# A change to a kernel

A Trainium2 kernel in raw Bass. Each change is traced through the code before it is run; then its result is given, and at the end why.

## The inputs

The reference program's inputs, by name, type and shape:

~~~text
L0_attn_x: float32 [1, 4096, 256]
L0_attn_w_in_local: float32 [768, 256]
L0_attn_b_in_local: float32 [768]
L0_attn_w_out_local: float32 [256, 256]
L0_attn_b_out_local: float32 [256]
L0_attn_w_in_global: float32 [768, 256]
L0_attn_b_in_global: float32 [768]
L0_attn_w_out_global: float32 [256, 256]
L0_attn_b_out_global: float32 [256]
L0_ffn_gate_weight: float32 [32, 256]
L0_ffn_e_score_correction_bias: float32 [32]
L0_ffn_experts_gate_up: float32 [32, 256, 256]
L0_ffn_experts_down: float32 [32, 256, 128]
L0_ffn_shared_gate_w: float32 [256, 256]
L0_ffn_shared_up_w: float32 [256, 256]
L0_ffn_shared_down_w: float32 [256, 256]
~~~

## The kernel

This version passes the check below. Parts that the changes do not touch are left out, as marked.

~~~python
from contextlib import ExitStack
import numpy as np
import concourse.bass as bass
from concourse import mybir
# ... lines 5 to 10 stand in the diff
P = 128
D = 256
KC = D // P
T = 4096
NT = T // P
E = 32
I = 128
SI = 256
TOPK = 6
# ... lines 20 to 24 left out
SEG = 64
NSEG = T // SEG
HL, HDL = 8, 32
# ... lines 28 to 34 stand in the diff
MAGIC = 0x5F3759DF
FILLER, CHOSEN = -3.0e38, 3.0e38
def positive(eng, sem, value):
    if isinstance(value, int) and value <= 0:
        return
    eng.wait_ge(sem, value)
def by_pairs(eng, n, body):
    body(0, 0)
    body(1, 1)
    with eng.Fori(1, n // 2) as pair:
# ... lines 45 to 60 left out
class Steps:
    def __init__(self, eng, sem):
        self.eng, self.sem, self.base, self.n = eng, sem, 0, 0
    def rebase(self, base):
        self.base, self.n = base, 0
    def did(self, ins):
        ins.then_inc(self.sem, 1)
        self.n += 1
    def sync(self):
        self.eng.wait_ge(self.sem, self.base + self.n)
# ... lines 71 to 73 left out
def build(nc, x_in, gate_t, gate_bias, wgu_in, wdn_in, wsg_in, wsu_in, wsd_in,
          wi_l, bi_l, wo_l, bo_l, wi_g, bi_g, wo_g, bo_g, out):
    ctx = ExitStack()
    with ctx:
        def sb(name, shape, dt=F32):
            return ctx.enter_context(nc.sbuf_tensor(name, shape, dt))
        def sem(name):
            return ctx.enter_context(nc.semaphore(name))
        rows_dram = nc.dram_tensor("dispatch_rows", [E * CAP, ROW], F32).ap()
# ... lines 83 to 85 left out
        wdn = sb("wdn", [P, E * D])
# ... lines 87 to 97 left out
        ident = sb("ident", [P, P])
        ones = sb("ones", [P, P])
        before = sb("before", [P, P])
# ... lines 101 to 103 left out
        iota_e = sb("iota_e", [P, E])
# ... lines 105 to 134 left out
        base = sb("base", [P, E])
        idx = sb("idx", [P, 4, 8], I32)
        tbl = sb("tbl", [P, 6, E])
        tcol = sb("tcol", [P, 12])
        etab = sb("etab", [P, 2 * P])
# ... lines 140 to 153 stand in the diff
        two_sums = [yb[:, 2 * j:2 * j + 2, :] for j in range(2)]
        third_sum = [red[:], sg[:].rearrange("p j i -> p (j i)")]
        xn = yb
# ... lines 157 to 159 left out
        def pair_rows(p):
# ... lines 161 to 165 left out
            return blk[:, 2 * (p % 2):2 * (p % 2) + 2, 0:D]
        ssg = sb("ssg", [P, 2, SI])
        hsh = sb("hsh", [P, 2, SI])
        diag = ssg[:].rearrange("p j (a b) -> p (j a) b", a=2)
        flat = ans[:].rearrange("p j n -> p (j n)")
# ... lines 171 to 180 stand in the diff
            "p (j c i) -> p j c i", j=2, c=KC)
        at = [0]
        def share(*shape):
            n = int(np.prod(shape))
            v = flat[:, at[0]:at[0] + n]
# ... lines 186 to 190 left out
        kt = sb("kt", [P, 2, 2 * P])[:]
# ... lines 192 to 209 left out
        vv = sb("vv", [P, 2, D])
# ... lines 211 to 213 left out
        prob = sb("prob", [P, HL, SEG])
# ... lines 215 to 223 left out
        ps = ctx.enter_context(nc.psum_tensor("ps", [P, 8, 512], F32))
# ... lines 225 to 236 left out
        class RouteSems:
            def __init__(self, n):
                s = lambda name: sem(f"{name}_{n}")
# ... lines 240 to 248 left out
                self.rx = s("rt_rx")
                self.slots = s("rt_slots")
                self.take = s("rt_take")
                self.scat = [s(f"rt_scat{q}") for q in range(4)]
                if n == 0:
                    self.sh_gu = s("sh_gu")
                    self.sh_sg = s("sh_sg")
# ... lines 256 to 263 stand in the diff
                s = lambda name: sem(f"{name}_{n}")
                self.cnt = s("tb_diag")
# ... lines 266 to 274 stand in the diff
                self.sg = s("ex_sg")
                self.h = s("ex_h")
                self.d = s("ex_d")
                self.y = s("ex_y")
                self.take = s("ex_take")
                self.scat = [s(f"ex_scat{q}") for q in range(ANSWERS)]
        class CombineSems:
            def __init__(self, n):
                s = lambda name: sem(f"{name}_{n}")
                self.ans = [[s(f"cb_ans{part}_{j}") for j in range(2)] for part in range(2)]
# ... lines 285 to 359 left out
        def load_experts(sp, p):
# ... lines 361 to 363 left out
            for k in range(2):
                sp.dma_start(rows_dram[bass.ds(p * (2 * CAP) + k * CAP, P), :], padt[:]).then_inc(padded, 16)
# ... lines 366 to 370 left out
        def sp_route(sp, s, more=None):
# ... lines 372 to 382 left out
            with sp.Fori(1, NT // 2) as p:
                pair(p)
        def sp_experts(sp, r, s):
            sp.wait_ge(s.tab, 1)
            for q in range(4):
# ... lines 388 to 408 stand in the diff
                sp.dma_start(sums_of[j][0], ans_v[i][:, 0:4 * D]).then_inc(s.ans[0][j], 16)
                positive(sp, s.own, i - 2)
                sp.dma_start(sums_of[j][1], ans_v[i][:, 4 * D:]).then_inc(s.ans[1][j], 16)
# ... lines 412 to 421 left out
        def sp_combine(sp, x, s):
# ... lines 423 to 428 left out
            def load_answers(i):
                j = i % 2
                for k, (a, b) in enumerate(PARTS):
# ... lines 432 to 434 left out
            for q in range(ANSWERS):
                sp.wait_ge(x.scat[q], 16 * (NB // ANSWERS))
            for i in range(NT):
# ... lines 438 to 445 stand in the diff
                    sp.wait_ge(s.gu, p + 1)
                    load_pair(p + 2)
                if i % 2 and i >= 5:
# ... lines 449 to 452 left out
        def make_consts(pool):
            st = Steps(pool, pstep)
            st.did(pool.memset(ones[:], 1.0))
# ... lines 456 to 479 left out
        def pool_route_fours(pool, s):
            def pair(p, q0):
                pool.wait_ge(s.slots, p + 1)
                pool.wait_ge(s.rx, p + 1)
                pool.sem_inc(s.take, 1)
                for m in range(2 * TOPK):
                    if m == 4 and pair_exists(p + 2) and not (isinstance(p, int) and p == 0):
                        pool.wait_ge(s.xn, p * 2 + 6)
                        pool.sem_inc(s.take, 1)
                    if m == 8 and pair_exists(p + 1):
                        pool.wait_ge(s.sel, p + 2)
                        pool.sem_inc(s.take, 1)
                    q, k = q0 + m // TOPK, m % TOPK
                    pool.indirect_dma_start(
                        out=rows_dram, out_offset=bass.IndirectOffsetOnAxis(ap=idx[:, q, k:k + 1], axis=0),
                        in_=rows[:, q, :], in_offset=None).then_inc(s.scat[q], 16)
            pairs_by_two(pool, lambda p, k: pair(p, 2 * k), NT // 2)
        def pool_route_paced(pool, s):
            def step_of(i, k):
                return ((a_s, i + 1), (a_o, i), (a_qk, i + 3), (a_out, i), (a_v, i + 2), (a_pt, i + 1))[k]
            def pair(p, q0):
                pool.wait_ge(s.slots, p + 1)
                pool.wait_ge(s.rx, p + 1)
                pool.sem_inc(s.take, 1)
                for t in range(2):
                    i = p * 2 + (6 + t)
                    for k in range(TOPK):
                        if exists(i):
                            event, value = step_of(i, k)
                            if not isinstance(value, int) or value <= NT:
                                pool.wait_ge(event, value)
                                pool.sem_inc(s.take, 1)
                        q = q0 + t
                        pool.indirect_dma_start(
                            out=rows_dram, out_offset=bass.IndirectOffsetOnAxis(ap=idx[:, q, k:k + 1], axis=0),
                            in_=rows[:, q, :], in_offset=None).then_inc(s.scat[q], 16)
            with pool.Fori(0, 6) as g:
                pair(g * 2, 0)
                pair(g * 2 + 1, 2)
# ... lines 519 to 532 stand in the diff
                pool.wait_ge(s.ans[1][i % 3], 16 * (i // 3 + 1))
                pool.tensor_tensor(two[:, 0:D], two[:, 0:D], two[:, D:], ALU.add).then_inc(s.pair, 1)
        def pool_combine(pool, s):
            def body(i, j):
                for k, sums in enumerate((two_sums[j][:, 0, :], two_sums[j][:, 1, :], third_sum[j])):
                    pool.wait_ge(s.red, i * 2 + (1 if k < 2 else 2))
                    if k:
                        pool.wait_ge(s.part, i * 3 + k)
                    pool.sem_inc(ppassed, 1)
                    pool.tensor_tensor(xtile(i), xtile(i), sums, ALU.add).then_inc(s.part, 1)
# ... lines 543 to 549 left out
        def mm(out_, lhs, rhs, start=True, stop=True):
            return nc.tensor.matmul(out_, lhs, rhs, start=start, stop=stop)
        def pe_route_t(pe, s, i, q, bank=RT):
            pe.wait_ge(s.xn, i + 1)
# ... lines 554 to 557 left out
            m.then_inc(s.xt, 1)
# ... lines 559 to 566 left out
        def pe_route_rk(pe, s, p, bank):
# ... lines 568 to 571 left out
            mm(rk(2, 1), ones[:], sel[:, 1, :], start=False).then_inc(s.rk, 1)
# ... lines 573 to 588 left out
        def pe_route(pe, s):
# ... lines 590 to 600 left out
            def body(p, k):
                if isinstance(p, int) and p == 0:
                    pe_route_rk(pe, s, p, VO)
                    pe_shared_gu(pe, s, 1, 1)
                    transposed(1, 1 - k)
                    for t in range(2):
                        pe_shared_dn(pe, s, t, t)
                    gate_up(1)
                    pe.wait_ge(s.rkr, 1)
                    pe_route_rk(pe, s, 1, VO)
                    return
                transposed(p + 1, 1 - k)
                if not (isinstance(p, int) and p == 1):
                    pe.wait_ge(s.rkr, p)
                    pe_route_rk(pe, s, p, VO)
                for t in range(2):
                    pe_shared_dn(pe, s, p * 2 + t, t)
                gate_up(p + 1)
# ... lines 619 to 624 left out
            pairs_by_two(pe, body, NT // 2)
        def pe_table(pe, s):
            pe.wait_ge(s.cnt, 1)
            for k in range(4):
                m = mm(ps[:, 0, k * P:(k + 1) * P], ones[:], diag[:, k, :])
# ... lines 630 to 636 stand in the diff
            return first + 16 * (n // LOADS + 1) if isinstance(n, int) else n * per + (first + 16 - per * b)
        def pe_experts(pe, s):
# ... lines 639 to 672 stand in the diff
            for n in range(8):
                step(n, n, m=0)
            with pe.Fori(1, NB // 8 - 1) as g:
                for q in range(8):
                    step(g * 8 + q, q)
            for n in range(NB - 8, NB + 2):
                step(n, n % 8, m=0)
        def pe_combine(pe, s):
            def gate_up(p):
# ... lines 682 to 691 left out
                m.then_inc(s.gu, 1)
            def down(i):
                pe.wait_ge(s.h, i // 2 + 1)
                positive(pe, s.sum, i - 3)
                for c in range(SI // P):
                    at_ = c * 2 * P + (i % 2) * P
# ... lines 698 to 706 left out
        def pe_sum(pe, s):
            def body(i, q):
                j = i % 3
                four = sums_of[j][0]
                pe.wait_ge(s.ans[0][j], 16 * (i // 3 + 1))
                positive(pe, s.sum, i - 3)
                for k in range(4):
                    m = mm(ps[:, q, 0:D], ident[:], four[:, k * D:(k + 1) * D], start=(k == 0), stop=(k == 3))
                m.then_inc(s.four, 1)
# ... lines 716 to 738 left out
            def last_means():
                pe.wait_ge(m_w, NT // 4)
                pe.wait_ge(a_xts, 4)
                mm(ps[:, EARLY, 0:NSEG], ones[:], minus_mean[:].rearrange("p n g -> p (n g)")).then_inc(g_p, 1)
# ... lines 743 to 830 left out
        def pe_out(pe, i):
            pe.wait_ge(a_ots, i + 1)
            positive(pe, a_x2, i)
            first = isinstance(i, int) and i < 2
# ... lines 835 to 840 left out
            else:
                if isinstance(i, int) and i == 2:
                    pe.wait_ge(g_v, 8)
                mm(ps[:, OUT, D:2 * D], selt[:], glob[:], start=False, stop=True).then_inc(a_out, 1)
        def pe_mix(pe, i, j):
# ... lines 846 to 848 left out
            for g in range(2):
                for r in range(4):
                    for half, bank in enumerate((HD, VO)):
                        keys, at_ = slice(half * SEG, (half + 1) * SEG), g * P + r * HDL
# ... lines 853 to 855 left out
        def pe_attend(pe, i, j, k, between):
            def turn(place):
# ... lines 858 to 863 left out
            else:
                pe.wait_ge(a_xts, min(i + 4, NT) if isinstance(i, int) else i + 4)
# ... lines 866 to 901 left out
        def pe_pass_b(pe, s, last_means):
            def body(p, k):
                def first():
                    if pair_exists(p - 2):
                        pe.wait_ge(s.ex, p - 1)
                    pe_route_t(pe, s, p * 2 - 2, 2 * (1 - k))
                def ranks():
                    if pair_exists(p - 2):
                        pe.wait_ge(a_ex, min(p * 2 + 2, NT) if isinstance(p, int) else p * 2 + 2)
                        pe_route_rk(pe, s, p - 2, RK_ATTEND)
                def second():
                    pe_route_lg(pe, s, p * 2 - 2, 2 * (1 - k))
                    pe_route_t(pe, s, p * 2 - 1, 2 * (1 - k) + 1)
                def before_prob():
                    ranks()
                    if pair_exists(p - 1):
                        second()
                odd = {}
                odd["before prob"] = before_prob
                if pair_exists(p - 1):
                    odd["after v"] = first
                    odd["last"] = lambda: pe_route_lg(pe, s, p * 2 - 1, 2 * (1 - k) + 1)
                if pair_exists(p - 3):
                    pe.wait_ge(s.rkr, p - 2)
                if pair_exists(p):
                    even = {}
                    if isinstance(p, int) and p < 2:
                        even, more = beside[2 * p], beside[2 * p + 1]
                        odd = {place: (lambda a=odd.get(place), b=more.get(place): [f() for f in (a, b) if f])
                               for place in ("after scores", "after qk", "after v", "before prob", "last")}
                    pe_attend(pe, p * 2, 0, k, even)
                    pe_attend(pe, p * 2 + 1, 1, k, odd)
                else:
                    if p == NT // 2:
                        pe_mix(pe, NT - 1, 1)
                        pe_out(pe, NT - 1)
                    ranks()
                    if pair_exists(p - 1):
                        first()
                        second()
                        odd["last"]()
            beside = [{"after scores": lambda: pe_t2(pe, 3, EARLY, 0), "after qk": last_means,
                       "before prob": lambda: pe.wait_ge(g_v, 1)},
# ... lines 945 to 949 left out
        def act_route_xt(act, s, i, q, bank=RT):
            j = q % 2
            act.wait_ge(s.xt, i + 1)
# ... lines 953 to 956 left out
            act.copy(xnt[:, j, :], ps[:, bank, 0:D]).then_inc(s.xts, 1)
# ... lines 958 to 961 left out
                           ACT.Exp, scale=-1.0).then_inc(s.ex, 1)
        def act_route_rows(act, s, p, k):
# ... lines 964 to 970 stand in the diff
                    for t in range(2):
                        act_route_xt(act, s, p * 2 + t, 2 * k + t)
# ... lines 973 to 978 left out
            def body(p, k):
                if isinstance(p, int) and p == 0:
                    act_route_rows(act, s, p, k)
                    shared(p)
                    transposed(p + 1, 1 - k)
                else:
                    shared(p)
                    transposed(p + 1, 1 - k)
                    act_route_rows(act, s, p, k)
            act_route_xt(act, s, 0, 0)
            act_route_xt(act, s, 1, 1, FIRST_RT)
# ... lines 990 to 999 stand in the diff
                positive(act, s.gu, n - 1)
                act.copy(staged[:, j, :, :], wgu[:, :, bass.ds(e * (2 * I), 2 * I)]).then_inc(s.staged, 1)
            def step(n, q, m=None):
                j = q % 2
                act.wait_ge(s.gu, n + 1)
                positive(act, s.h, n - 1)
# ... lines 1006 to 1021 stand in the diff
                step(n, n, m=0)
            with act.Fori(1, NB // 4 - 1) as g:
                for q in range(4):
                    step(g * 4 + q, q)
            for n in range(NB - 4, NB):
                step(n, n % 4, m=0)
        def act_combine(act, s):
            for p in range(NT // 2):
                act.wait_ge(s.gu, p + 1)
                positive(act, s.h, p - 1)
                act.activation(pair_ssg[p % 2], ps[:, 2 * (p % 2), :], ACT.Silu).then_inc(s.sg, 1)
        def act_exp_table(act, x):
            act.wait_ge(x.h, NB)
# ... lines 1035 to 1044 left out
        def act_v(act, i, j):
            act.wait_ge(a_v, i + 1)
            positive(act, a_o, i - 1)
            act.copy(vv[:, j, :], ps[:, VO, V0:V0 + D]).then_inc(a_vs, 1)
# ... lines 1049 to 1057 left out
        def act_heads(act, i):
            act.wait_ge(a_o, i + 1)
            positive(act, a_out, i)
            act.copy(ot.rearrange("p (c q) -> p c q", c=KC), ps[:, HD:VO + 1, 0:P]).then_inc(a_ots, 1)
# ... lines 1062 to 1064 left out
        def act_xt(act, i, n, bank=T2, at_=AFTER_S):
            act.wait_ge(a_xt, i + 1)
            positive(act, a_v, i - 3)
            act.copy(rows_t(n), ps[:, bank, at_:at_ + D]).then_inc(a_xts, 1)
        def act_prob(act, i):
            act.wait_ge(a_pt, i + 1)
            positive(act, a_o, i)
            act.copy(pt.rearrange("p (g r) q -> p g (r q)", g=2), ps[:, QK:QK + 2, 0:4 * SEG]).then_inc(a_pts, 1)
        def act_attend(act, i, p, j, k, between):
            def turn(place):
# ... lines 1075 to 1082 left out
            for h in range(HL):
                r, c = h % 4, h // 4
                at_ = 2 * r + c
                a = act.activation(ssub[:, at_, :], ps[:, r, c * SEG:(c + 1) * SEG], ACT.Exp,
                                   bias=nmax[:, h:h + 1], scale=float(HDL) ** -0.5,
                                   accum_out=psum_[:, at_:at_ + 1])
# ... lines 1089 to 1098 left out
        def act_pass_b(act, s):
            def body(p, k):
                even, odd = {}, {}
                if isinstance(p, int) and p == 1:
                    even["first"] = lambda: act_seg_exp(act)
                if pair_exists(p - 2):
                    even["first"] = lambda: act_route_ex(act, s, p - 2)
                if pair_exists(p - 1):
                    odd["after v"] = lambda: act_route_xt(act, s, p * 2 - 2, 2 * (1 - k))
                def last():
                    if pair_exists(p - 1):
                        act_route_xt(act, s, p * 2 - 1, 2 * (1 - k) + 1)
                    if pair_exists(p - 2):
                        act_route_rows(act, s, p - 2, k)
                odd["last"] = last
                if pair_exists(p):
                    act_attend(act, p * 2, p, 0, k, even)
                    act_attend(act, p * 2 + 1, p, 1, k, odd)
                else:
                    act_route_ex(act, s, p - 2)
                    if p == NT // 2:
                        act_prob(act, NT - 1)
                        act_heads(act, NT - 1)
                        for t in range(2):
                            act_route_xt(act, s, p * 2 - 2 + t, 2 * (1 - k) + t)
                    act_route_rows(act, s, p - 2, k)
# ... lines 1125 to 1134 left out
        def inverse_root(st, var, y, a, b, steps=3):
# ... lines 1136 to 1152 left out
        def v_statistics(v, st, i, n, steps=3, at=0):
# ... lines 1154 to 1192 left out
        def v_route_six(v, st, s, p):
# ... lines 1194 to 1204 left out
            v.tensor_scalar(sel[:, 0:2, :], mrep[:, :, 0:E], CHOSEN, None, ALU.is_equal).then_inc(s.sel, 1)
        def v_route_ranks(v, st, s, p, bank):
# ... lines 1207 to 1209 left out
            v.tensor_tensor(base[:], ps[:, bank, RK0 + 2 * E:RK0 + 3 * E], base[:], ALU.add).then_inc(s.rkr, 1)
# ... lines 1211 to 1236 left out
        def v_pairs(v, st, body, last, steps, rest=2):
# ... lines 1238 to 1240 left out
            groups = (NT // 2 - rest) // 2
# ... lines 1242 to 1250 left out
        def v_route(v, st, s):
# ... lines 1252 to 1255 left out
            def hidden(p):
                for t in range(2):
                    v.wait_ge(s.sh_sg, p * 2 + t + 1)
                    positive(v, s.sh_d, p * 2 + t - 1)
                    v.tensor_tensor(hsh[:, t, :], ssg[:, t, :], ps[:, SHARED_GU + t, SI:2 * SI],
                                    ALU.mult).then_inc(s.sh_h, 1)
            def add_shared(p):
                for t in range(2):
                    v.wait_ge(s.sh_d, p * 2 + t + 1)
                    v.scalar_tensor_tensor(out=xtile(p * 2 + t), in0=ps[:, SHARED_DN + t, 0:D], scalar=HALF,
                                           in1=xtile(p * 2 + t), op0=ALU.mult, op1=ALU.add).then_inc(s.sh_x, 1)
            def body(p, k):
                if isinstance(p, int) and p == 0:
                    v_norm(v, s, 1, 1, 2)
                    v_route_groups(v, st, s, 0)
                    v_route_six(v, st, s, 0)
                    v_route_weights(v, st, s, 0, 0)
                    v_route_ranks(v, st, s, 0, VO)
                    v_route_slots(v, st, s, 0, 0)
                    hidden(0)
                    v.wait_ge(ld_x[1], 16)
                    statistics(2)
                    v_norm(v, s, 2, 0, 0)
                    v_route_groups(v, st, s, 1)
                    v_route_six(v, st, s, 1)
                    v_route_weights(v, st, s, 1, 1)
                    v_route_ranks(v, st, s, 1, VO)
                    v_route_slots(v, st, s, 1, 1)
                    add_shared(0)
                    return
                if isinstance(p, int) and p == 1:
                    hidden(1)
                    add_shared(1)
                    v.wait_ge(ld_x[2], 16)
                    return
                if pair_exists(p + 1):
                    v_norm(v, s, p + 1, 1 - k, 2 - 2 * k)
                v_route_groups(v, st, s, p)
                v_route_six(v, st, s, p)
                hidden(p)
                v_route_ranks(v, st, s, p, VO)
                v_route_weights(v, st, s, p, k)
                v_route_slots(v, st, s, p, k)
                add_shared(p)
                if k == 0:
                    statistics(p + 2)
# ... lines 1302 to 1307 left out
        def v_table(v, st, r, s):
# ... lines 1309 to 1314 left out
            for h in range(2):
# ... lines 1316 to 1334 left out
                st.did(v.tensor_scalar(diag[:, h, :], ident[:], ecol, None, ALU.mult))
                st.did(v.tensor_scalar(diag[:, 2 + h, :], ident[:], fcol, None, ALU.mult))
                st.then(v.tensor_scalar(diag_twice[:, h, :], ident[:], tcol[:, 10 + h:11 + h], None, ALU.mult))
            v.sem_inc(s.cnt, 1)
            v.wait_ge(s.bc, 1)
            st.did(v.tensor_copy(etab[:], ps[:, 0, 0:2 * P]))
            st.did(v.tensor_scalar(skip, ps[:, 1, 0:2 * P], iota_blk[:, 0:1], float(NOWHERE),
                                   ALU.is_gt, ALU.mult))
            st.then(v.tensor_copy(itab[:], ps[0:1, 0, :]))
# ... lines 1344 to 1389 stand in the diff
                v.tensor_tensor(xtile(i), sums_of[i % 3][1][:, 0:D], xtile(i), ALU.add).then_inc(s.own, 1)
            def stats_of(i):
                v.wait_ge(s.sum, i + 1)
                st.sync()
                v.sem_inc(vpassed, 1)
                st.did(v.bn_stats(stats[:], xtile(i)))
# ... lines 1396 to 1399 left out
            def roots(g, turn):
# ... lines 1401 to 1405 left out
                else:
                    newton(st, rstd4[:], a, b, 1)
                    if turn == 3:
                        four = slice(g * 4, g * 4 + 4)
# ... lines 1410 to 1413 left out
                        v.scalar_tensor_tensor(out=minus_mean[:, four, :], in0=share_rstd[:, four, :], scalar=-1.0,
                                               in1=mv[:, four, 0:1].to_broadcast([P, 4, 2]),
                                               op0=ALU.mult, op1=ALU.mult).then_inc(m_w, 1)
            def final(i, q):
                v.wait_ge(s.own, i + 1)
                v.wait_ge(s.four, i + 1)
                v.tensor_tensor(xtile(i), ps[:, q, 0:D], xtile(i), ALU.add).then_inc(s.sum, 1)
            def body(g, q):
                i = g * 4 + q
                done, turn = (g - 1, q - 1) if q else (g - 2, 3)
                if exists(i):
                    if exists(i - 2):
                        stats_of(i - 2)
                    own(i)
                    if i in (12, 14):
                        v_xn2(v, (i - 12) // 2)
                    if exists(i - 2):
                        finish_stats((q + 2) % 4)
                    if exists(i - 1):
                        final(i - 1, (q + 3) % 4)
                elif i == NT:
                    v_xn2(v, 2)
                    stats_of(NT - 2)
                    finish_stats(2)
                if 0 <= done < NT // 4:
                    roots(done, turn)
                if i == NT:
                    final(NT - 1, 3)
                    v_xn2(v, 3)
                    stats_of(NT - 1)
                    finish_stats(3)
            v.wait_ge(ld_small, N_SMALL)
            for k, b in enumerate((bil, big)):
                for c in range(KC):
                    v.tensor_copy(bvb[:, k * KC + c, :],
                                  b[:, 2 * KC + c:2 * KC + c + 1].to_broadcast([P, NSEG])).then_inc(row_b, 1)
# ... lines 1450 to 1462 left out
        def v_combine(v, st, s):
            def hidden(p):
                v.wait_ge(s.sg, p + 1)
                positive(v, s.d, p * 2 - 2)
                v.tensor_tensor(pair_hsh[p % 2], pair_ssg[p % 2], ps[:, 2 * (p % 2) + 1, :],
                                ALU.mult).then_inc(s.h, 1)
            def final(i):
                v.wait_ge(s.part, i * 3 + 3)
                v.wait_ge(s.d, i + 1)
                v.scalar_tensor_tensor(out=xtile(i), in0=ps[:, 4 + i % 4, 0:D], scalar=HALF, in1=xtile(i),
                                       op0=ALU.mult, op1=ALU.add).then_inc(s.sum, 1)
            def sums(i):
# ... lines 1475 to 1478 left out
                v.tensor_tensor(two_sums[j], a[:, 0:2, :], a[:, 2:4, :], ALU.add).then_inc(s.red, 1)
                v.wait_ge(s.ans[1][j], 16 * (i // 2 + 1))
                positive(v, s.part, i * 3 - 3)
                v.tensor_tensor(third_sum[j], a[:, 4, :], a[:, 5, :], ALU.add).then_inc(s.red, 1)
# ... lines 1483 to 1490 left out
        def v_seg_means(v, st):
# ... lines 1492 to 1494 left out
            v.tensor_tensor(seg_t.rearrange("p (c s) -> p c s", c=KC),
                            ps[:, MEANS, 0:KC * NSEG].rearrange("p (c s) -> p c s", c=KC),
                            seg_v[:, 0:NSEG].unsqueeze(1).to_broadcast([P, KC, NSEG]), ALU.add).then_inc(g_v, 1)
        def v_seg_qkv(v):
            v.wait_ge(g_p, 3)
            v.tensor_tensor(seg_qk, ps[:, GL, 0:4 * NSEG].rearrange("p (m t) -> p m t", m=4),
                            big[:, 0:4].unsqueeze(2).to_broadcast([P, 4, NSEG]), ALU.add).then_inc(g_v, 1)
            v.tensor_copy(seg_v[0:NSEG, :], ps[0:NSEG, GL, D:2 * D]).then_inc(g_v, 1)
        def v_seg_scores(v, st):
# ... lines 1504 to 1507 left out
            v.tensor_tensor(seg_sub[0:NSEG, HG:2 * HG, :].rearrange("p (c r) k -> p r c k", c=2), sview,
                            mview.unsqueeze(3).to_broadcast([NSEG, 2, 2, NSEG]), ALU.subtract).then_inc(g_v, 1)
# ... lines 1510 to 1515 left out
        def v_seg_mix(v):
            v.wait_ge(g_p, 6)
            v.tensor_tensor(red[0:NSEG, :].rearrange("p (h d) -> p h d", h=HG),
                            ps[0:NSEG, GL, D:2 * D].rearrange("p (h d) -> p h d", h=HG),
                            seg_rden[:].unsqueeze(2).to_broadcast([NSEG, HG, HDG]), ALU.mult).then_inc(g_v, 1)
# ... lines 1521 to 1523 left out
        def v_seg_out(v):
            v.wait_ge(g_p, 8)
            v.tensor_tensor(glob[:], ps[0:NSEG, GL, D:2 * D], glob[:], ALU.add).then_inc(g_v, 1)
# ... lines 1527 to 1531 left out
        def v_xn2(v, i):
            positive(v, a_xt, i)
            v.tensor_scalar(xn2, xtile(i), mean_of(i), rstd[:, bass.ds(i, 1)],
                            ALU.subtract, ALU.mult).then_inc(a_xn, 1)
# ... lines 1536 to 1538 left out
        def v_attend(v, st, i, between):
            def turn(place):
# ... lines 1541 to 1560 left out
        def v_pass_b(v, st, s, last_roots):
            def body(p, k):
# ... lines 1563 to 1619 left out
        def _(sp):
# ... lines 1621 to 1633 left out
        def _(pool):
# ... lines 1635 to 1642 left out
        def _(pe):
# ... lines 1644 to 1656 left out
        def _(act):
# ... lines 1658 to 1667 left out
        def _(v):
# ... lines 1669 to 1709 left out
~~~

## The check

Each version is built for the chip and then run in the instruction-level simulator with its race detector on. The run must end, and the outputs must be finite and agree with the reference within bounds. A version can fail by a data race, a semaphore race, a deadlock, NaN or inf, wrong values, a read of memory that it has not written, or a refusal by the build. The simulator fills memory that was never written with NaN and refuses most reads of bytes that still belong to an earlier tile. The race detector takes semaphore waits and drains, with what follows from them, as order. Queue order serves between TensorE's matmuls and transposes, except in the row-tile case below; on another engine it does not order a compute instruction's write after an earlier compute instruction's read, whatever the distance. It also counts as data races, when nothing orders them, two engines on one PSUM bank and 32-partition quadrant, reads included; two matmuls from different row tiles of one tiling mode into one bank and quadrant; and two Pool instructions in which different Q7 cores both read or both write the same 16 partitions, the cores being counted from each operand's start partition. A wait on an engine's compute instruction covers its earlier compute instructions. Most reads of SBUF or PSUM bytes last written under another tensor's name are refused, padding included.

## Change 1, to the kernel above

~~~diff
--- before.py
+++ after.py
@@ -5,6 +5,7 @@
 F32 = mybir.dt.float32
 I32 = mybir.dt.int32
 U32 = mybir.dt.uint32
+U16 = mybir.dt.uint16
 ALU = mybir.AluOpType
 ACT = mybir.ActivationFunctionType
 X_AXIS = mybir.AxisListType.X
@@ -28,7 +29,8 @@
 HG, HDG = 4, 64
 EPS = 1e-5
 ROW = D + 2 * E
-COL_W, COL_DEST = D, D + E
+PLANE = ROW // 2
+COL_W, COL_DEST = D // 2, PLANE + D // 2
 CAP = P + T
 NOWHERE = 2 * T * TOPK
 NB = 224
@@ -140,14 +142,18 @@
         itab = sb("itab", [1, 4 * P], I32)
         blk = sb("blk", [P, 4, ROW])
         rows = blk
+        def planes(tiles):
+            return tiles.bitcast(U16).rearrange("p q (h x) -> p q h x", h=2)
+        def halves(tiles):
+            return tiles.bitcast(U16).rearrange("p q (d h) -> p q h d", h=2)
         xbt = sb("xbt", [P, 2, D])
         sg = sb("sg", [P, 2, I])
         hb = sb("hb", [P, 2, I])
         yb = sb("yb", [P, 4, D])
-        picked = sb("picked", [P, 2, E])
-        wcol = sb("wcol", [P, 8])
-        dcol = sb("dcol", [P, 8])
-        didx = sb("didx", [P, 8], I32)
+        picked = xbt[:, 0, :].rearrange("p (q h e) -> p q h e", q=4, h=2)
+        mine = xbt[:, 1, 0:4 * E].rearrange("p (q e) -> p q e", q=4)
+        wd = sb("wd", [P, 2, 4, 2])
+        didx = sb("didx", [P, 16], I32)
         ans = sb("ans", [P, 2, TOPK * D])
         PARTS = ((0, 4), (4, TOPK))
         red = sb("red", [P, D])
@@ -171,10 +177,17 @@
         cmp_ = flat[:, 0:E * E].rearrange("p (e j) -> p e j", e=E)
         diag_twice = flat[:, E * E:E * E + 2 * P].rearrange("p (h b) -> p h b", h=2)
         skip = flat[:, E * E + 2 * P:E * E + 4 * P]
-        more_rows = flat[:, E * E + 4 * P:E * E + 4 * P + 4 * ROW].rearrange("p (q r) -> p q r", q=4)
         more_answers = flat[:, 0:4 * D].rearrange("p (q d) -> p q d", q=4)
-        def block_rows(q):
-            return blk[:, q, :] if q < 4 else more_rows[:, q - 4, :]
+        def turned_rows(q):
+            if q < 4:
+                return blk[:, q, 0:D]
+            return (prob[:].rearrange("p h k -> p (h k)") if q < 6 else kt.rearrange("p m n -> p (m n)")
+                    )[:, q % 2 * D:(q % 2 + 1) * D]
+        def turned_halves(q):
+            return turned_rows(q).bitcast(U16).rearrange("p (c r) -> p c r", c=KC)
+        def pairs_of(k):
+            four = blk[:, :, D:ROW] if k == 0 else vv[:, 0, :].rearrange("p (q x) -> p q x", q=4)
+            return four.rearrange("p q (h e) -> p q h e", h=2)
         def block_answers(q):
             return yb[:, q, :] if q < 4 else more_answers[:, q - 4, :]
         staged = flat[:, E * E + 4 * P:E * E + 4 * P + 2 * KC * 2 * I].rearrange(
@@ -256,8 +269,9 @@
                     self.sh_h = s("sh_h")
                     self.sh_d = s("sh_d")
                     self.sh_x = s("sh_x")
-        LOADS, ANSWERS = 4, 8
+        LOADS, ANSWERS, PICKED, LISTS = 8, 8, 4, 16
         row_loads = [sem(f"ex_ld{q}") for q in range(LOADS)]
+        pair_loads = [sem(f"ex_pairs{k}") for k in range(2)]
         class ExpertSems:
             def __init__(self, n):
                 self.n = n
@@ -266,9 +280,9 @@
                 self.bc = s("tb_bc")
                 self.tab = s("tb_tab")
                 self.ld = row_loads
+                self.pairs = pair_loads
                 self.loaded_by_now = n * 16 * (NB // LOADS)
-                self.tx = s("ex_tx")
-                self.xt = s("ex_xt")
+                self.paired_by_now = n * 16 * (NB // 2)
                 self.pick = s("ex_pick")
                 self.staged = s("ex_staged")
                 self.gu = s("ex_gu")
@@ -388,21 +402,38 @@
                 sp.wait_ge(r.scat[q], 16 * TOPK * (NT // 4))
             sp.wait_ge(padded, 16 * E)
             sp.wait_ge(ld_small, N_SMALL)
-            def body(g, peeled):
-                for q in range(LOADS):
-                    n = g * LOADS + q
-                    first = sp.value_load(itab[0:1, bass.ds(n + 2 * P, 1)], min_val=0, max_val=E * CAP - P)
-                    if not peeled:
-                        sp.wait_ge(s.tx, n - (LOADS - 1))
-                        sp.wait_ge(s.pick, n * 2 - (2 * LOADS - 2))
-                    sp.dma_start(block_rows(q), rows_dram[bass.ds(first, P), :]).then_inc(s.ld[q], 16)
-            body(0, True)
-            with sp.Fori(1, NB // LOADS) as g:
-                body(g, False)
+            first = [sp.alloc_register(f"first{k}_{s.n}") for k in range(2)]
+            def load(n, q, m=None):
+                at_ = sp.snap(first[q % 2], min_val=0, max_val=E * CAP - P)
+                if m is None or n + 1 < NB:
+                    sp.reg_load(first[1 - q % 2], itab[0:1, bass.ds(n + 1 + 2 * P, 1)])
+                block_rows = rows_dram[bass.ds(at_, P), :]
+                positive(sp, s.gu, n - (LOADS - 1))
+                sp.dma_start_transpose(
+                    out=turned_halves(q % LOADS),
+                    in_=block_rows.bitcast(U16).rearrange("r (h x) -> (r h) x", h=2)[:, 0:D]
+                    ).then_inc(s.ld[q % LOADS], 16)
+                positive(sp, s.pick, n // PICKED - 1 if isinstance(n, int) else turn_of(n, q) - 1)
+                sp.dma_start(pairs_of(q // PICKED % 2)[:, q % PICKED],
+                             block_rows.rearrange("r (h x) -> r h x", h=2)[:, :, D // 2:]
+                             ).then_inc(s.pairs[q // PICKED % 2], 16)
+            def turn_of(n, q):
+                return groups[0] * 2 + q // PICKED
+            groups = [None]
+            sp.reg_load(first[0], itab[0:1, 2 * P:2 * P + 1])
+            for n in range(8):
+                load(n, n, m=0)
+            with sp.Fori(1, NB // 8 - 1) as g:
+                groups[0] = g
+                for q in range(8):
+                    load(g * 8 + q, q)
+            for n in range(NB - 8, NB):
+                load(n, n % 8, m=0)
         def sp_sum(sp, x, s):
             ans_v = answers_dram.rearrange("(n p k) d -> n p (k d)", p=P, k=TOPK)
             for q in range(ANSWERS):
                 sp.wait_ge(x.scat[q], 16 * (NB // ANSWERS))
+            sp.wait_ge(x.pick, NB // PICKED)
             for i in range(NT):
                 j = i % 3
                 positive(sp, s.four, i - 2)
@@ -438,8 +469,7 @@
                 load_answers(i)
                 p = i // 2
                 if i == 1:
-                    sp.wait_ge(x.tx, NB)
-                    sp.wait_ge(x.pick, 2 * NB)
+                    sp.wait_ge(x.gu, NB)
                     load_pair(8)
                     load_pair(9)
                 elif i % 2 and 9 <= p + 1 < NT // 2 - 2:
@@ -519,14 +549,14 @@
             for p in range(12, NT // 2):
                 pair(p, 2 * (p % 2))
         def pool_experts(pool, s):
-            with pool.Fori(0, NB // ANSWERS) as g:
-                for q in range(ANSWERS):
-                    pool.wait_ge(s.y, g * ANSWERS + (q + 1))
+            with pool.Fori(0, NB // LISTS) as g:
+                for q in range(LISTS):
+                    pool.wait_ge(s.y, g * LISTS + (q + 1))
                     pool.sem_inc(s.take, 1)
                     pool.indirect_dma_start(
                         out=answers_dram, out_offset=bass.IndirectOffsetOnAxis(ap=didx[:, q:q + 1], axis=0),
-                        in_=block_answers(q), in_offset=None, bounds_check=T * TOPK - 1,
-                        oob_is_err=False).then_inc(s.scat[q], 16)
+                        in_=block_answers(q % ANSWERS), in_offset=None, bounds_check=T * TOPK - 1,
+                        oob_is_err=False).then_inc(s.scat[q % ANSWERS], 16)
         def pool_sum(pool, s):
             for i in range(NT):
                 two = sums_of[i % 3][1]
@@ -630,7 +660,7 @@
             for h in range(2):
                 m = mm(ps[:, 1, h * P:(h + 1) * P], ones[:], diag_twice[:, h, :])
             m.then_inc(s.bc, 1)
-        TX, GU, DN = 0, 2, 6
+        GU, DN = 0, 4
         def loaded(s, n, b):
             per = 16 // LOADS
             first = s.loaded_by_now
@@ -639,34 +669,25 @@
             expert = [pe.alloc_register(f"expert{j}_{s.n}") for j in range(2)]
             pe.wait_ge(s.tab, 1)
             pe.wait_ge(ld_exp, 16 * 3 * (NT // 2))
-            def tx(n, q):
-                b = q % LOADS
-                pe.wait_ge(s.ld[b], loaded(s, n, b))
-                for c in range(KC):
-                    m = pe.transpose(ps[:, TX + q % 2, c * P:(c + 1) * P], block_rows(b)[:, c * P:(c + 1) * P], ident[:])
-                m.then_inc(s.tx, 1)
             def step(n, q, m=None):
                 j = q % 2
                 if m is None or n < NB:
                     pe.wait_ge(s.staged, n + 1)
-                    pe.wait_ge(s.xt, n + 1)
+                    pe.wait_ge(s.ld[q % LOADS], loaded(s, n, q % LOADS))
+                    xt = turned_rows(q % LOADS)
                     for half in range(2):
                         for c in range(KC):
                             g = mm(ps[:, GU + q % 4, half * P:(half + 1) * P],
                                    staged[:, j, c, half * I:(half + 1) * I],
-                                   xbt[:, j, c * P:(c + 1) * P], start=(c == 0), stop=(c == KC - 1))
+                                   xt[:, c * P:(c + 1) * P], start=(c == 0), stop=(c == KC - 1))
                     g.then_inc(s.gu, 1)
                 if m is None or n >= 2:
                     e = pe.snap(expert[j], min_val=0, max_val=E - 1)
                     pe.wait_ge(s.h, n - 1)
-                    positive(pe, s.y, n - 3)
-                    mm(ps[:, DN + j, 0:D], hb[:, j, :], wdn[:, bass.ds(e * D, D)]).then_inc(s.d, 1)
-                if m is None or n + 2 < NB:
-                    tx(n + 2, (q + 2) % 8)
+                    positive(pe, s.y, n - 5)
+                    mm(ps[:, DN + (q + 2) % 4, 0:D], hb[:, j, :], wdn[:, bass.ds(e * D, D)]).then_inc(s.d, 1)
                 if m is None or 1 <= n < NB + 1:
                     pe.reg_load(expert[1 - j], itab[0:1, bass.ds(n - 1, 1)])
-            tx(0, 0)
-            tx(1, 1)
             return step
         def pe_experts_run(pe, s):
             step = pe_experts(pe, s)
@@ -964,7 +985,8 @@
             for q in (2 * k, 2 * k + 1):
                 positive(act, s.scat[q], visits(p, k, 2, 16 * TOPK))
             act.wait_ge(s.xn, p * 2 + 2)
-            act.copy(rows[:, 2 * k:2 * k + 2, 0:D], xn[:, 2 * k:2 * k + 2, :]).then_inc(s.rx, 1)
+            act.copy(planes(rows[:, 2 * k:2 * k + 2, :])[:, :, :, 0:D],
+                     halves(xn[:, 2 * k:2 * k + 2, :])).then_inc(s.rx, 1)
         def act_route(act, s):
             def transposed(p, k):
                 if pair_exists(p):
@@ -990,10 +1012,6 @@
             act_route_ex(act, s, 0)
             pairs_by_two(act, body, NT // 2)
         def act_experts(act, s):
-            def xt_copy(n, j):
-                act.wait_ge(s.tx, n + 1)
-                positive(act, s.gu, n - 1)
-                act.copy(xbt[:, j, :], ps[:, TX + j, 0:D]).then_inc(s.xt, 1)
             expert = [act.alloc_register(f"staged_expert{j}_{s.n}") for j in range(2)]
             def stage(n, j):
                 e = act.snap(expert[j], min_val=0, max_val=E - 1)
@@ -1006,16 +1024,13 @@
                 act.activation(sg[:, j, :], ps[:, GU + q, 0:P], ACT.Silu).then_inc(s.sg, 1)
                 if m is None or n + 2 < NB:
                     stage(n + 2, j)
-                    xt_copy(n + 2, j)
                 if m is None or n + 3 < NB:
                     act.reg_load(expert[1 - j], itab[0:1, bass.ds(n + 3, 1)])
             act.wait_ge(s.tab, 1)
             act.wait_ge(ld_exp, 16 * 3 * (NT // 2))
             for j in range(2):
                 act.reg_load(expert[j], itab[0:1, j:j + 1])
-            xt_copy(0, 0)
             stage(0, 0)
-            xt_copy(1, 1)
             stage(1, 1)
             act.reg_load(expert[0], itab[0:1, 2:3])
             for n in range(4):
@@ -1344,46 +1359,63 @@
             v.sem_inc(s.tab, 1)
         def v_experts(v, st, s):
             start = st.base + st.n
-            st.rebase(start)
-            def pick(n, q):
-                b = q % LOADS
-                v.wait_ge(s.ld[b], loaded(s, n, b))
-                positive(v, s.pick, n * 2)
-                positive(v, s.y, n - 3)
-                for k, (col, out_) in enumerate(((COL_W, wcol), (COL_DEST, dcol))):
-                    v.scalar_tensor_tensor(
-                        out=picked[:, k, :], in0=iota_e[:], scalar=etab[:, bass.ds(n, 1)],
-                        in1=block_rows(b)[:, col:col + E], op0=ALU.is_equal, op1=ALU.mult,
-                        accum_out=out_[:, q:q + 1]).then_inc(s.pick, 1)
-            def step(n, q, m=None):
+            def mark(n):
+                st.did(v.tensor_tensor(
+                    mine, iota_e[:].unsqueeze(1).to_broadcast([P, PICKED, E]),
+                    etab[:, bass.ds(n, PICKED)].unsqueeze(2).to_broadcast([P, PICKED, E]), ALU.is_equal))
+            def take(k, paired):
+                v.wait_ge(s.pairs[k], paired)
+                st.sync()
+                v.tensor_tensor(picked, pairs_of(k), mine.unsqueeze(2).to_broadcast([P, PICKED, 2, E]),
+                                ALU.mult).then_inc(s.pick, 1)
+            def reduce_(k, group):
+                v.wait_ge(s.pick, group + 1)
+                st.did(v.tensor_reduce(wd[:, k], picked, X_AXIS, ALU.add))
+            def lists(n, q):
+                k = q // PICKED % 2
+                st.sync()
+                st.did(v.tensor_tensor(didx[:, q:q + PICKED], wd[:, k, :, 1], skip[:, bass.ds(n, PICKED)], ALU.add))
+            def step(n, q, turn, m=None):
                 j = q % 2
                 if m is None or n < NB:
                     v.wait_ge(s.sg, n + 1)
                     positive(v, s.d, n - 1)
                     v.tensor_tensor(hb[:, j, :], ps[:, GU + q % 4, P:2 * P], sg[:, j, :], ALU.mult).then_inc(s.h, 1)
                 if m is None or n >= 2:
-                    at_, k = (q + 6) % 8, (q + 6) % 8 % ANSWERS
-                    per = 16 // ANSWERS
+                    b = (q - 2) % LISTS
+                    k = b % ANSWERS
+                    v.wait_ge(s.d, n - 1)
                     positive(v, s.scat[k],
-                             16 * ((n - 2) // ANSWERS) if isinstance(n, int) else n * per - (2 + k) * per)
-                    st.did(v.tensor_tensor(didx[:, k:k + 1], dcol[:, at_:at_ + 1], skip[:, bass.ds(n - 2, 1)], ALU.add))
-                    v.wait_ge(s.d, n - 1)
-                    v.wait_ge(s.pick, n * 2 - 2)
-                    v.tensor_scalar(block_answers(k), ps[:, DN + j, 0:D], wcol[:, at_:at_ + 1], None, ALU.mult).then_inc(s.y, 1)
+                             16 * ((n - 2) // ANSWERS) if isinstance(n, int) else turn * 32 + 16 * ((q - 2) // ANSWERS))
                     st.sync()
-                if m is None or n + 2 < NB:
-                    pick(n + 2, (q + 2) % 8)
-            pick(0, 0)
-            pick(1, 1)
-            for n in range(16):
-                step(n, n % 8, m=0)
-            with v.Fori(2, NB // 8 - 1) as g:
-                for q in range(8):
-                    st.rebase(g * 8 + (start + q - 2))
-                    step(g * 8 + q, q)
-            st.rebase(start + NB - 8 - 2)
-            for n in range(NB - 8, NB + 2):
-                step(n, n % 8, m=0)
+                    v.tensor_scalar(block_answers(k), ps[:, DN + b % 4, 0:D], wd[:, b // PICKED % 2, b % PICKED, 0:1],
+                                    None, ALU.mult).then_inc(s.y, 1)
+                phase, group = q % PICKED, q // PICKED + 1
+                if m is None or n // PICKED * PICKED + PICKED < NB:
+                    if phase == 0:
+                        mark(n + PICKED)
+                    elif phase == 1:
+                        take(group % 2, s.paired_by_now + 64 * (group // 2 + 1) + (
+                            n // LISTS * 128 if isinstance(n, int) else turn * 128))
+                    elif phase == 2:
+                        reduce_(group % 2, n // PICKED + 1 if isinstance(n, int) else turn * 4 + group)
+                    else:
+                        lists(n + 1, (q + 1) % LISTS)
+            mark(0)
+            take(0, s.paired_by_now + 64)
+            reduce_(0, 0)
+            lists(0, 0)
+            for n in range(LISTS):
+                step(n, n, None, m=0)
+            base_n = st.base + st.n
+            with v.Fori(1, NB // LISTS - 1) as g:
+                st.rebase(g * 12 + (base_n - 12))
+                for q in range(LISTS):
+                    step(g * LISTS + q, q, g)
+                assert st.n == 12, st.n
+            st.rebase(base_n + (NB // LISTS - 2) * 12)
+            for n in range(NB - LISTS, NB + 2):
+                step(n, n % LISTS, None, m=0)
         def v_sum(v, st, s):
             def own(i):
                 v.wait_ge(s.pair, i + 1)
~~~

### Trace

1. The hunks, in order.
- `U16` is added; `PLANE = ROW // 2` = 160; `COL_W, COL_DEST` = 128, 288.
- `planes`/`halves` are u16 views; `picked` and `mine` move into `xbt`; `wd` [P,2,4,2] and `didx` [P,16] replace `wcol`, `dcol` and the old `didx`.
- `more_rows` goes; `turned_rows(q)` uses `blk`, `prob`, `kt`; `pairs_of(k)` uses `blk[:, :, D:ROW]` or `vv[:, 0, :]`.
- `LOADS` 4→8, `PICKED` 4, `LISTS` 16; `pair_loads`; `tx`, `xt` go.
- `sp_experts` gets a transposing DMA and a plain pair DMA per block; `sp_sum` and `sp_combine` waits change.
- `pool_experts` goes by 16; the PE loses `tx`, with `GU, DN = 0, 4`.
- `act_route_rows` writes u16 planes; ACT loses `xt_copy`; `v_experts` is rewritten.

2. Row layout. A row has 320 fp32 = 640 u16. `planes` gives h in 2, x of 320 u16; `[:, :, :, 0:D]` holds 256 u16 of half h, which is 128 fp32 words. Plane 0 is words 0..127, then words 128..159 (`COL_W`=128, E=32). Plane 1 is words 160..287, then 288..319 (`COL_DEST`=288). These tile 320 exactly. `halves` splits each fp32 of `xn` into low and high u16, in order (q,h,d), matching the output. The ACT copy has u16 on both sides, and a u16 would be exact even through fp32, being below 2^24. Values survive.

3. Transposing DMA. The source is `[(r h), 0:256]`: 256 rows by 256 u16 columns, with row pitch 320 u16. The transpose has 256 columns and 256 rows (r h). The output `turned_halves` is `turned_rows(q)` as 512 u16, viewed `(c r)`, c=2, r=256. Element [p, c, 2r+h] = half h of x[r, c*128+p]. As fp32, `xt[:, c*P + r]` = x[r, c*128+p], which is the wanted rhs for chunk c. The dtype is 2-byte and 256 is a multiple of 16, which agrees with what the Trainium skill's DMA page asks. The destination is SBUF. Start bytes: `blk` rows have a pitch of 1280 bytes, a multiple of 32; `prob`, `kt` halves start at 0 and 1024. The 3-D destination form cannot be judged by the printed lines.

4. Are the slots disjoint? `turned_rows(0..3)` take `blk[:, q, 0:256]`; `pairs_of(0)` takes `blk[:, :, 256:320]`. The second is [P,4,64], split h=2, e=32. `pairs_of(1)` uses `vv[:, 0, :]` 256 = 4×64. `prob` is [P,8,64] = 512 = two blocks; `kt` [P,2,256] = 512, two blocks, q 6,7 with `q % 2`. Disjoint.

5. Who used `prob`, `kt`, `vv` before? Pass b attends before one experts phase. SP waits on `s.tab` and scatters of `r`, which follow DVE's table and the last route, itself after the last attention. `prob` readers: pe transposes of prob for NT-1, before `pe_mix(NT-1)`; `vv` is read in that mix; `kt` earlier. The last routes (`pe_route_t` for NT-2 and NT-1) come after `pe_out(NT-1)` in PE order, so `s.tab` covers them through the count. In the first phase nothing has used these. After the first phase, attention overwrites `prob`, `kt` and `vv`. Their readers are GU matmuls, covered by `s.y`/`s.d`, and DVE picks. ACT writes `vv` at attention 0 after `a_v` from PE; PE issued it after its sum waits on `s.ans`, answers loaded by SP after `x.scat` and `x.pick`, which the diff adds. Ordered.

6. Semaphore counts on `s.ld`. `per` = 16//8 = 2; `first = loaded_by_now` = n·16·28. For integer n: `first + 16*(n//8+1)`. For symbolic n = 8g+b: `n*2 + (first+16-2b)` = 16g+16+first. Right. `pair_loads`: 4 loads per group per semaphore, 64 per visit; each takes NB/2 = 112 loads, 16·112 = `paired_by_now`. For group G: k = G%2, count 64·(G//2+1).
In `take` at q phase 1, group = q//4+1 in 1..4 (q<16), so G = 4·turn+group; G//2+1 = 2·turn + group//2 + 1; times 64 is 128·turn + 64(group//2+1). Right; with group 4, k=0, 64·3, right for G=4. For the tail n in 208..223 with q = n%16: 208//16 = 13, right. Is the wait mixed with a later visit's increments? The visit's next pair load on the same k (group G+2) waits `s.pick >= G+1`, which follows the take. Its value for n in group G' is `n//4 - 1` = G'-1. For G'=G+2 that is G+1. That closes it.

7. Load reuse of `turned`. Load n waits `s.gu >= n-7`, i.e. block n-8 done. Exact. The GU wait is `m is None`-safe: `positive` skips n ≤ 7. In phase 2, the first loads wait on nothing in `s.gu`, but `s.tab` covers.

8. SP registers. `at_` snaps `first[q%2]`, then loads the other with n+1. For n=223 m=0 the load is skipped. In the loop g runs 1..26, n = 8..215; the tail 216..223. The register holding 216 is `first[0]`, q=0. Right. `groups[0]*2 + q//4` = n//4. Right.

9. Deadlock test. The SP queue is in order: pair load for group G' waits `pick >= G'-1`. Group 2's pair load (n=8) waits pick 1, from `take(0)` before the loop. Load n=12 waits pick 2, taken in DVE step n=1; that needs group 1's pairs, n=4..7, issued before. Step 5 takes group 2 (n=8..11): SP needs gu 4 for n=11, and pick 1. PE gu 4 needs `staged` 4, which ACT gives after sg. DVE step 5 comes after step 4, so gu 5 exists. No cycle: take of group G at step 4G-3 needs load 4G+3, needing gu 4G-4; present.

10. Two transpose streams: all are on SP, one stream. Remaining hazards are DMA versus DVE hidden state, none. Does any other DMA transposing exist? None printed.

11. `picked` in `xbt[:, 0, :]`: 4·2·32 = 256; `mine` 128. Is each write ordered against earlier reads on DVE? `mark(n)` writes `mine`, read by the previous `take`. That take incremented `pick`, and `reduce_` waited on it. Closed. `take` overwrites `picked`, read by the previous `reduce_`, which did `st.did`; `st.sync()` in take closes it. `reduce_` writes `wd[:, k]`, read by `lists` two groups ago (synced) and by `tensor_scalar` of blocks of group G-2. At step n=4(G-1)+2, the block of step n is n-2 = 4(G-1), so group G-2's last block 4G-5 was written at step 4G-3, one step before. Its completion is `s.y`, not an `st` step.

12. Is that y observed by DVE before `reduce_(G)` at step 4G-2? DVE waits at step 4G-2: `s.sg`, `s.d >= n-1`. PE's down matmul waits, of `s.y`, for `n-5` only. Is there a wait on a later DVE instruction? "A wait on an engine's compute instruction covers its earlier compute instructions." After step 4G-3's scalar op comes `take` (phase 1), with `.then_inc(s.pick)`; `reduce_` waits for `pick >= group+1`. That take follows the scalar op, so the wait covers it. Closed.

13. `didx` slots: `lists` at phase 3 writes didx columns for group G at slots 4G%16, whose old readers are scatters of blocks 16 earlier. At step 4G-1, writes cover blocks 4G..4G+3 over 4G-16..4G-13. The DVE wait `s.scat[k]` at step n for block n-2 = 4G-3 demands `16*((n-2)//8)`, i.e. block n-10 = 4G-11 has been scattered. Earlier steps covered 4G-12, 4G-13 and below. All closed. Symbolic: turn·32 + 16·((q-2)//8), with q<2 giving -16: n-2 = 16g+q-2, floor/8 = 2g-1. Right. `(q-2) % 16` right.

14. `hb` and `sg`: hb[j] write waits `s.d >= n-1`, block n-2 done. `GU+q%4` banks 0..3: PE writes block n after `staged` n+1. Block n-4's bank was read by ACT `sg` and DVE `h`; PE step n-1 waited `h >= n-2`, covering n-3. Closed. DN bank 4+(n-2)%4 waits `y >= n-5`, blocks up to n-6. Closed. Does PE's `q+2` agree with `b%4`=(q-2)%4? Yes.

15. `staged[j]` is rewritten by `stage(n+2)` with `positive(s.gu, n-1)` for n+2, so gu n+1. Closed. ACT writes sg[j] after `s.h` n-1. The first GU write to bank 0/1 after the table: `etab` and `skip` read banks 0, 1 before `s.tab`. PE waits `s.tab`. Banks 4..7 in the first steps: earlier ACT/DVE readers are route ones, and in the second phase attention ones, before tab. Later, sum's PE writes bank q 0..3 after answers, which follow all y.

16. Steps per turn: `mark`, `reduce_`, `lists` = 3 per group, 4 groups = 12, as asserted. Rebase: first 16 steps give base_n; g=1 gives base_n. Tail: base_n + 12·12, with g 1..12. Right. In `v_sum` `st` continues: previously `st.rebase(start)` existed; now `st.base + st.n` remains consistent. The tail does groups for n//4·4+4<224, so group 55 is last: G total 56 = `x.pick, NB//PICKED`. Right. But code after `v_experts`, or callers, might assume a per-phase total; `st` carries its own base.

17. DRAM rows ahead of each expert's own: padding from `padt`. Previously `rows_dram` padding of full ROW; the same.  Extra rows in a short block are the same expert's earlier rows or pad. `weights` in `rows` go through `COL_W`, `COL_DEST` in `v_route_weights`, partly hidden, using `COL_*:+E`. NaN risk: u16 halves of unwritten rows equal earlier behaviour.

18. `flat` users: `staged` at E·E+4P stays; `more_answers` is 0:1024 over `cmp_`, only 1024 = E·E, so `skip` survives. `xbt` has other users in hidden lines; SP's combine waits `x.gu, NB` before loading into slots. `load_pair(8)` may reuse `xbt`, `blk` or others; `picked` reads finish with reduce_ at step 218, while gu = NB is reached at PE step 223, which waited `h >= 222`, DVE step 221, after reduce_. Plus `load_pair` into `blk[...0:D]` seems covered by gu. DVE's `h` of step 221 also covers `reduce_`. The answers loader precedes it with `x.scat`. Ordered.

19. Forecast. The riskiest new access is `reduce_` overwriting `wd` beside the weight reads, closed by `v.wait_ge(s.pick, group + 1)`; next is the transposing DMA's operand form. No printed line shows a failure, so a pass is forecast, with residual risk in the build's handling of the transpose.

Verdict before the run: it passes the check (chance of passing: 72 in 100).

### Result

The version produced NaN or inf.

~~~text
NonfiniteError: blk has 63 nan elements, 0.15380859375%
~~~

## Trying a fix

The message reports 63 NaN elements in a read of `blk`, 0.1538 percent of 40960 elements: 128 rows of `ROW` = 320 fp32 words, the size of `in_=rows[:, q, :]` in the dispatch scatters. The new `act.copy(planes(...), halves(...))` packs two low halves of neighbouring values into each word of plane 0. Such a word is no number: the upper of the two halves supplies its sign and exponent. Of 16384 words about one in 256, or 64, has an all-ones exponent, which fits 63. Both scatters still read these words as F32. The repair has to move the row as integers, on both sides so that no cast arises, in `pool_route_fours` and `pool_route_paced`. The loads already read plane data as `U16`, and only the weight and destination words as F32.

~~~diff
--- before.py
+++ after.py
@@ -522,6 +522,6 @@
                     q, k = q0 + m // TOPK, m % TOPK
                     pool.indirect_dma_start(
-                        out=rows_dram, out_offset=bass.IndirectOffsetOnAxis(ap=idx[:, q, k:k + 1], axis=0),
-                        in_=rows[:, q, :], in_offset=None).then_inc(s.scat[q], 16)
+                        out=rows_dram.bitcast(I32), out_offset=bass.IndirectOffsetOnAxis(ap=idx[:, q, k:k + 1], axis=0),
+                        in_=rows[:, q, :].bitcast(I32), in_offset=None).then_inc(s.scat[q], 16)
             pairs_by_two(pool, lambda p, k: pair(p, 2 * k), NT // 2)
         def pool_route_paced(pool, s):
@@ -542,6 +542,6 @@
                         q = q0 + t
                         pool.indirect_dma_start(
-                            out=rows_dram, out_offset=bass.IndirectOffsetOnAxis(ap=idx[:, q, k:k + 1], axis=0),
-                            in_=rows[:, q, :], in_offset=None).then_inc(s.scat[q], 16)
+                            out=rows_dram.bitcast(I32), out_offset=bass.IndirectOffsetOnAxis(ap=idx[:, q, k:k + 1], axis=0),
+                            in_=rows[:, q, :].bitcast(I32), in_offset=None).then_inc(s.scat[q], 16)
             with pool.Fori(0, 6) as g:
                 pair(g * 2, 0)
~~~

Both scatters then carry 32-bit integers, for which no bit pattern is NaN, and source and destination keep one dtype, so the bytes and the row offsets stay as they were. The semaphores and waits do not change. The remaining risk is a refusal of the integer view of `rows_dram` in the indirect form, or a fault in the expert phase that the early stop hid, above all in the transposing load. A pass is more likely than not. Chance of passing: 77 in 100.

The patched version passed the check.

The pass confirms that the check accepts both scatters as I32; no chip run was made. The patch only quiets the check: both versions move the same bytes, row offsets and order stay, and nothing is given up. No run tested either scatter's hunk alone. The message names the tensor `blk` but no access. That the access was a scatter's read follows from the count of 40960 elements, and the pass bears it out, since the patch changes only the scatters' operand views.

## Why change 1 failed

The rule, that a float source of these scatters must hold no NaN pattern even though only bytes move, comes from the message and is borne out by the pass with integer operands. Before the change each scattered data word was a whole `xn` value, so a finite `xn` kept the F32 operand finite. The high plane still looks like ordinary floats, because the upper half of each of its words carries a real sign, exponent and top mantissa bits.

Only the checker objects. By the Trainium skill's DMA page, the default operation is a memcpy, and a cast is a transfer whose source and destination dtypes differ.

The trace in hindsight. Step 2 is true as far as it goes, but it stopped short. It established that the planes tile the row and closed with "Values survive." It followed the u16 writer but no reader of the same bytes under float32. The Pool scatters, `in_=rows[:, q, :]`, are printed and the change left them alone. No step visited their dtype, although step 2 had already stated that `halves` splits each value into low and high halves.

Step 17 raised "NaN risk" and closed it with "equal earlier behaviour". That looked only at unwritten rows and does not hold for the written ones.

Step 18 has a slip that changes nothing: in PE step 223 the `gu` matmuls come before that step's wait `h >= 222`. The last `h` wait ahead of `gu` = NB is therefore `h >= 221`, from DVE step 220, which is still after `reduce_` at step 218.

Step 19 ranked the `wd` overwrite and the transpose's operand form as riskiest, and missed this operand. The patched version leaves both as they were and passes.

To carry over. When a change stores split halves of floats in a float32 buffer, list every instruction that still reads those bytes as float32, plain copies by DMA included. This check refuses NaN bit patterns that a DMA reads and moves in an operand of a float dtype even where only bytes are moved; the same bytes in an integer operand pass.
